# A change to a kernel

A Trainium2 kernel in Tile. Each change is traced through the code before it is run; then its result is given, and at the end why.

## The inputs

The reference program's inputs, by name, type and shape:

~~~text
L0_attn_a_x: float32 [16, 512, 256]
L0_attn_a_Wq: float32 [256, 256]
L0_attn_a_bq: float32 [256]
L0_attn_a_Wk: float32 [256, 256]
L0_attn_a_bk: float32 [256]
L0_attn_a_Wv: float32 [256, 256]
L0_attn_a_bv: float32 [256]
L0_attn_a_Wo: float32 [256, 256]
L0_attn_a_bo: float32 [256]
L0_attn_b_Wqkv: float32 [256, 768]
L0_attn_b_Wout: float32 [256, 256]
L0_attn_b_bout: float32 [256]
L0_ffn_w_gate: int32 [768, 256]
L0_ffn_w_up: int32 [768, 256]
L0_ffn_w_down: int32 [256, 768]
~~~

## The kernel

This version passes the check below.

~~~python
from contextlib import ExitStack
import concourse.bass as bass
import concourse.tile as tile
from concourse import mybir
from concourse.masks import make_identity
from concourse._compat import with_exitstack
F32 = mybir.dt.float32
I32 = mybir.dt.int32
AF = mybir.ActivationFunctionType
ALU = mybir.AluOpType
AX = mybir.AxisListType
PSUM = bass.MemoryType.PSUM
P = 128
S = 512
D = 256
H = 16
DH = 16
FF = 768
NT = S // P
NC = D // P
NF = FF // P
HALF = 32
NG = 4
WIN = P + 2 * HALF
W = NG + WIN
KC = W // 2
STARTS = [min(max(P * t - HALF, 0), S - WIN) for t in range(NT)]
SCALE = 0.25
DEQUANT = 1.0 / 127.0
EPS = 1e-5
MASKED = -1.0e30
C_PAR = 0
C_HEAD = C_PAR + 2
C_PERM = C_HEAD + 8
C_COS = C_PERM + P
C_SIN = C_COS + S
C_MASK = C_SIN + S
C_ALL = C_MASK + NT * W
G_MASK = 0
G_DIAG = G_MASK + NT * W
G_SEL = G_DIAG + D
G_ALL = G_SEL + NG
U = 64
NU = S // U
KP = HALF + S + HALF
B_SLOTS = 150.0
SWAP = [i ^ 1 for i in range(32)]
@with_exitstack
def kernel_body(
    ctx: ExitStack,
    tc: tile.TileContext,
    x: bass.AP,
    wq: bass.AP,
    wk: bass.AP,
    wv: bass.AP,
    wo: bass.AP,
    bqk: bass.AP,
    bv: bass.AP,
    bo: bass.AP,
    wqkv: bass.AP,
    wout: bass.AP,
    bout: bass.AP,
    w_gate: bass.AP,
    w_up: bass.AP,
    w_down: bass.AP,
    c_all: bass.AP,
    c_glob: bass.AP,
    c_spread: bass.AP,
    out: bass.AP,
):
    nc = tc.nc
    B = x.shape[0]
    const = ctx.enter_context(tc.tile_pool(name="const", bufs=1))
    xpool = ctx.enter_context(tc.tile_pool(name="xpool", bufs=3))
    w1 = ctx.enter_context(tc.tile_pool(name="w1", bufs=1))
    w2 = ctx.enter_context(tc.tile_pool(name="w2", bufs=2))
    w3 = ctx.enter_context(tc.tile_pool(name="w3", bufs=3))
    ps_s = ctx.enter_context(tc.tile_pool(name="ps_s", bufs=1, space=PSUM))
    ps_y = ctx.enter_context(tc.tile_pool(name="ps_y", bufs=1, space=PSUM))
    ps_u = ctx.enter_context(tc.tile_pool(name="ps_u", bufs=3, space=PSUM))
    def load_x(b):
        t = xpool.tile([P, NT, D], F32, tag="x", name=f"x_{b}")
        nc.sync.dma_start(t, x[b].rearrange("(t p) d -> p t d", p=P))
        return t
    x_next = load_x(0)
    ident = const.tile([P, P], F32, tag="ident", name="ident")
    make_identity(nc, ident)
    masks = const.tile([P, C_PERM], F32, tag="masks", name="masks")
    nc.scalar.dma_start(masks, c_all[:, 0:C_PERM])
    perm = w1.tile([P, P], F32, tag="db", name="perm")
    nc.scalar.dma_start(perm, c_all[:, C_PERM : C_PERM + P])
    cos = const.tile([P, S], F32, tag="cos", name="cos")
    nc.scalar.dma_start(cos, c_all[:, C_COS : C_COS + S])
    sins = const.tile([P, S], F32, tag="sins", name="sins")
    nc.scalar.dma_start(sins, c_all[:, C_SIN : C_SIN + S])
    cglob = const.tile([H * NG, G_ALL - G_DIAG], F32, tag="cglob", name="cglob")
    nc.scalar.dma_start(cglob, c_glob[:, G_DIAG:G_ALL])
    par_mask = masks[:, C_PAR : C_PAR + 2]
    head_mask = masks[:, C_HEAD : C_HEAD + 8]
    g_diag = cglob[:, 0:D]
    g_sel = cglob[:, D : D + NG]
    def load_w(ap, name, n=NC):
        t = const.tile([P, n, ap.shape[1]], F32, tag=name, name=name)
        nc.sync.dma_start(t, ap.rearrange("(c p) e -> p c e", p=P))
        return t
    wq_sb = load_w(wq, "wq_sb")
    wk_sb = load_w(wk, "wk_sb")
    wv_sb = load_w(wv, "wv_sb")
    wo_sb = load_w(wo, "wo_sb")
    bqk_sb = const.tile([P, 2, NC], F32, tag="bqk_sb", name="bqk_sb")
    nc.scalar.dma_start(bqk_sb, bqk)
    bv_sb = const.tile([P, NC], F32, tag="bv_sb", name="bv_sb")
    nc.scalar.dma_start(bv_sb, bv.rearrange("(c p) -> p c", p=P))
    bias_sb = {}
    for name, ap in (("bo", bo), ("bout", bout)):
        t = const.tile([P, D], F32, tag=name, name=name)
        nc.scalar.dma_start(t, ap.partition_broadcast(P))
        bias_sb[name] = t
    sign = const.tile([P, 1], F32, tag="sign", name="sign")
    nc.vector.tensor_reduce(sign, perm, AX.X, ALU.add, negate=True)
    nc.vector.tensor_scalar(sins, sins, sign, None, ALU.mult)
    mask3 = const.tile([P, 3, P], F32, tag="mask3", name="mask3")
    nc.gpsimd.memset(mask3, 0.0)
    for i in range(2):
        rows = mask3[U * i : U * i + U]
        for low in (True, False):
            nc.gpsimd.affine_select(
                out=rows,
                in_=rows,
                pattern=[[0, 3], [1 if low else -1, P]],
                compare_op=ALU.is_ge,
                fill=MASKED,
                base=0 if low else 2 * HALF,
                channel_multiplier=-1 if low else 1,
            )
    nc.gpsimd.memset(mask3[0:U, 0, 0 : HALF + NG], MASKED)
    nc.gpsimd.memset(mask3[U:P, 2, P - HALF : P], MASKED)
    def dequant(ap, name, n, by):
        raw = w1.tile([P, n, ap.shape[1]], I32, tag="ht", name=f"raw_{name}")
        nc.sync.dma_start(raw, ap.rearrange("(c p) e -> p c e", p=P))
        t = const.tile([P, n, ap.shape[1]], F32, tag=name, name=name)
        nc.vector.tensor_scalar(t, raw, by, None, ALU.mult)
        return t
    wg_sb = dequant(w_gate, "wg_sb", NC, DEQUANT)
    wu_sb = dequant(w_up, "wu_sb", NC, DEQUANT)
    wd_sb = dequant(w_down, "wd_sb", NF, 0.5 * DEQUANT)
    wqkv_sb = load_w(wqkv, "wqkv_sb")
    wout_sb = load_w(wout, "wout_sb")
    neg_half = const.tile([P, NT], F32, tag="neg_half", name="neg_half")
    nc.gpsimd.memset(neg_half, -0.5)
    va = const.tile([P, NT, H // 2, 3, DH], F32, tag="va", name="va")
    vb = const.tile([P, NT, H // 2, 3, DH], F32, tag="vb", name="vb")
    vw = [const.tile([P, NT, H // 2, 3, DH], F32, tag=f"vw{i}", name=f"vw{i}") for i in range(2)]
    kp = const.tile([P, NC, KP], F32, tag="kp", name="kp")
    for t in (va, vb, *vw, kp):
        nc.gpsimd.memset(t, 0.0)
    ps = ps_u.tile([P, S], F32, tag="u", name="ps_bo")
    for kc in range(NC):
        nc.tensor.matmul(
            ps[:, :D],
            bv_sb[:, kc : kc + 1].to_broadcast([P, P]),
            wo_sb[:, kc, :],
            start=(kc == 0),
            stop=(kc == NC - 1),
        )
    nc.vector.tensor_tensor(bias_sb["bo"], bias_sb["bo"], ps[:, :D], ALU.add)
    def layernorm_t(xt, tag):
        stats = w2.tile([P, NT, 6], F32, tag="stats", name=f"stats_{tag}")
        mv = w2.tile([P, NT, 2], F32, tag="mv", name=f"mv_{tag}")
        for t in range(NT):
            nc.vector.bn_stats(stats[:, t, :], xt[:, t, :])
            nc.vector.bn_aggr(mv[:, t, :], stats[:, t, :])
        rstd = w2.tile([P, NT], F32, tag="rstd", name=f"rstd_{tag}")
        nc.gpsimd.tensor_scalar(rstd, mv[:, :, 1], EPS, None, ALU.add)
        nc.gpsimd.tensor_tensor(rstd, rstd, neg_half, ALU.pow)
        xn = w1.tile([P, NT, D], F32, tag="xn", name=f"xn_{tag}")
        for t in range(NT):
            nc.vector.tensor_scalar(
                xn[:, t, :],
                xt[:, t, :],
                mv[:, t, 0:1],
                rstd[:, t : t + 1],
                ALU.subtract,
                ALU.mult,
            )
        xnt = w2.tile([P, NC, S], F32, tag="xnt", name=f"xnt_{tag}")
        for c in range(NC):
            ps = ps_u.tile([P, S], F32, tag="u", name=f"lt_{tag}_{c}")
            for t in range(NT):
                nc.tensor.transpose(
                    ps[:, t * P : (t + 1) * P], xn[:, t, c * P : (c + 1) * P], ident
                )
            if c == 0:
                nc.vector.tensor_copy(xnt[:, c, :], ps)
            else:
                nc.scalar.copy(xnt[:, c, :], ps)
        return xnt
    def add_bias(xt, name):
        nc.gpsimd.tensor_tensor(
            xt, xt, bias_sb[name].unsqueeze(1).to_broadcast([P, NT, D]), ALU.add
        )
    def project_out(xt, t, y_of, w_sb, n, tag):
        po = ps_u.tile([P, S], F32, tag="u", name=f"po_{tag}_{t}")
        for c in range(n):
            nc.tensor.matmul(
                po[:, :D], y_of(c), w_sb[:, c, :], start=(c == 0), stop=(c == n - 1)
            )
        nc.vector.tensor_tensor(xt[:, t, :], xt[:, t, :], po[:, :D], ALU.add)
    def values(dst, xnt, w_sb, lo, tag):
        for t in range(NT):
            ps = ps_u.tile([P, S], F32, tag="u", name=f"psv_{tag}_{t}")
            for kc in range(NC):
                nc.tensor.matmul(
                    ps[:, :D],
                    xnt[:, kc, t * P : (t + 1) * P],
                    w_sb[:, kc, lo : lo + D],
                    start=(kc == 0),
                    stop=(kc == NC - 1),
                )
            src = ps[:, :D].rearrange("p (g two d) -> p g two d", two=2, d=DH)
            if t % 2:
                nc.vector.tensor_copy(dst[:, t, :, 0::2, :], src)
            else:
                nc.scalar.copy(dst[:, t, :, 0::2, :], src)
            yield 0.9
    def channels(xnt, w_sb, lo, tag):
        ps = ps_u.tile([P, S], F32, tag="u", name=f"psc_{tag}")
        for kc in range(NC):
            nc.tensor.matmul(
                ps, w_sb[:, kc, lo : lo + P], xnt[:, kc, :], start=(kc == 0), stop=(kc == NC - 1)
            )
        return ps
    def by_channel(rden, n, pool, tag):
        rdc = pool.tile([P, n, H, DH], F32, tag="xn" if n > 1 else "rdc", name=f"rdc_{tag}")
        nc.gpsimd.tensor_copy(rdc, rden.unsqueeze(3).to_broadcast([P, n, H, DH]))
        return rdc.rearrange("p n h d -> p n (h d)")
    def split_heads(dst, src, oc):
        for par in range(2):
            nc.vector.tensor_scalar(
                dst[:, par, oc, :], src, par_mask[:, par : par + 1], None, ALU.mult
            )
    def window_attention(b, xt):
        xnt = layernorm_t(xt, f"a{b}")
        add_bias(xt, "bo")
        yield 1.0
        q = [w3.tile([P, S], F32, tag="tmp", name=f"q_{b}_{oc}") for oc in range(NC)]
        qp = w1.tile([P, 2, NC, S], F32, tag="qa", name=f"qa_{b}")
        for oc in range(NC):
            ps = channels(xnt, wk_sb, oc * P, f"ka{b}_{oc}")
            nc.scalar.activation(
                kp[:, oc, HALF : HALF + S], ps, AF.Identity, bias=bqk_sb[:, 1, oc : oc + 1]
            )
            ps = channels(xnt, wq_sb, oc * P, f"qa{b}_{oc}")
            nc.scalar.activation(q[oc], ps, AF.Identity, bias=bqk_sb[:, 0, oc : oc + 1])
            split_heads(qp, q[oc], oc)
            yield 3.6
        yield from values(va, xnt, wv_sb, 0, f"a{b}")
        nc.sync.dma_start(vw[0][HALF:P], va[0 : P - HALF])
        nc.sync.dma_start(vw[0][0:HALF, 1:NT], va[P - HALF : P, 0 : NT - 1])
        nc.sync.dma_start(vw[1][0 : P - HALF], va[HALF:P])
        nc.sync.dma_start(vw[1][P - HALF : P, 0 : NT - 1], va[0:HALF, 1:NT])
        kg = w1.tile([P, NC, 8, NG], F32, tag="kg", name=f"kg_{b}")
        for oc in range(NC):
            nc.gpsimd.tensor_tensor(
                kg[:, oc],
                kp[:, oc, HALF : HALF + NG].unsqueeze(1).to_broadcast([P, 8, NG]),
                head_mask.unsqueeze(2).to_broadcast([P, 8, NG]),
                ALU.mult,
            )
        sgp = ps_u.tile([P, NT, H * NG], F32, tag="u", name=f"sgp_{b}")
        for t in range(NT):
            for oc in range(NC):
                nc.tensor.matmul(
                    sgp[:, t, oc * 32 : oc * 32 + 32],
                    q[oc][:, t * P : (t + 1) * P],
                    kg[:, oc],
                    start=True,
                    stop=True,
                )
        sg = w1.tile([P, NT, H, NG], F32, tag="sg", name=f"sg_{b}")
        nc.vector.tensor_copy(sg, sgp.rearrange("p t (h n) -> p t h n", n=NG))
        xg = w1.tile([P, NC, H, NG], F32, tag="xg", name=f"xg_{b}")
        nc.gpsimd.tensor_copy(xg, xnt[:, :, 0:NG].unsqueeze(2).to_broadcast([P, NC, H, NG]))
        vg_ps = ps_u.tile([P, S], F32, tag="u", name=f"vgp_{b}")
        for kc in range(NC):
            nc.tensor.matmul(
                vg_ps[: H * NG, :D],
                xg[:, kc],
                wv_sb[:, kc, :],
                start=(kc == 0),
                stop=(kc == NC - 1),
            )
        vg = w1.tile([H * NG, D], F32, tag="vg", name=f"vg_{b}")
        nc.vector.tensor_tensor(vg, vg_ps[: H * NG, :D], g_diag, ALU.mult)
        yield 1.5
        y_glob = global_queries(b, q)
        yield 3.0
        def scores(t):
            mask = mask3[:, 0 if t == 0 else 2 if t == NT - 1 else 1, :]
            sc = w2.tile([P, NC, 4, 2, P + NG], F32, tag="sc", name=f"sc_{b}_{t}")
            flat = sc.rearrange("p c j two w -> p (c j two) w")
            small = w2.tile([P, 2, H], F32, tag="small", name=f"sm_{b}_{t}")
            rden = w2.tile([P, 1, H], F32, tag="rden_a", name=f"rda_{b}_{t}")
            kept[t] = sc, flat, rden
            nc.vector.tensor_copy(flat[:, :, P:], sg[:, t])
            for jj in (0, 2):
                ps = [
                    ps_u.tile([P, NC, 2, P], F32, tag="u", name=f"sa_{b}_{t}_{jj + i}")
                    for i in range(2)
                ]
                for oc in range(NC):
                    for par in range(2):
                        for half in range(2):
                            for i in range(2):
                                rows = slice(32 * (jj + i), 32 * (jj + i) + 32)
                                u = 2 * t + half
                                nc.tensor.matmul(
                                    ps[i][U * half : U * half + U, oc, par, :],
                                    qp[rows, par, oc, u * U : (u + 1) * U],
                                    kp[rows, oc, u * U : u * U + P],
                                    start=True,
                                    stop=True,
                                )
                for i in range(2):
                    nc.vector.tensor_tensor(
                        sc[:, :, jj + i, :, 0:P],
                        ps[i],
                        mask.unsqueeze(1).unsqueeze(1).to_broadcast([P, NC, 2, P]),
                        ALU.add,
                    )
                for oc in range(NC):
                    part = sc[:, oc, jj : jj + 2].rearrange("p j two w -> p (j two) w")
                    hs = slice(8 * oc + 2 * jj, 8 * oc + 2 * jj + 4)
                    nc.vector.tensor_reduce(small[:, 0, hs], part, AX.X, ALU.max, negate=True)
                    nc.gpsimd.tensor_tensor(
                        part,
                        part,
                        small[:, 0, hs].unsqueeze(2).to_broadcast([P, 4, P + NG]),
                        ALU.add,
                    )
                    nc.scalar.activation(part, part, AF.Exp, scale=SCALE)
                    nc.vector.tensor_reduce(small[:, 1, hs], part, AX.X, ALU.add)
                yield 2.4
            nc.vector.reciprocal(rden[:, 0, :], small[:, 1, :])
        def weighted(t):
            sc, flat, rden = kept.pop(t)
            pg_ps = ps_u.tile([P, S], F32, tag="u", name=f"pgp_{b}_{t}")
            pq = w2.tile([P, H, NG], F32, tag="pq", name=f"pq_{b}_{t}")
            nc.gpsimd.tensor_copy(pq, flat[:, :, P:])
            nc.tensor.transpose(pg_ps[: H * NG, :P], pq.rearrange("p h n -> p (h n)"), ident)
            rdc = by_channel(rden, 1, w1, f"a{b}_{t}")
            for oc in range(NC):
                nc.tensor.transpose(
                    pg_ps[:, (1 + oc) * P : (2 + oc) * P],
                    rdc[:, 0, oc * P : (oc + 1) * P],
                    ident,
                )
            pg = w2.tile([P, 1 + NC, P], F32, tag="pg", name=f"pgs_{b}_{t}")
            nc.vector.tensor_copy(pg[: H * NG, 0, :], pg_ps[: H * NG, :P])
            nc.scalar.copy(pg[:, 1:, :], pg_ps[:, P : 3 * P])
            db = pg[:, 1:, :]
            parts = [(oc, par) for oc in range(NC) for par in range(2)]
            pts = []
            def turn(oc, par):
                ps = ps_u.tile([P, 4, P], F32, tag="u", name=f"tp_{b}_{t}_{oc}_{par}")
                for j in range(4):
                    nc.tensor.transpose(ps[:, j, :], sc[:, oc, j, par, 0:P], ident)
                pt = w3.tile([P, 4, P], F32, tag="pt", name=f"pt_{b}_{t}_{oc}_{par}")
                if par:
                    nc.vector.tensor_copy(pt, ps)
                else:
                    nc.scalar.copy(pt, ps)
                pts.append(pt)
            turn(*parts[0])
            yield 0.8
            y_ps = ps_u.tile([P, NC, P], F32, tag="u", name=f"ya_{b}_{t}")
            for n, (oc, par) in enumerate(parts):
                if n + 1 < len(parts):
                    turn(*parts[n + 1])
                if n == 0:
                    for c in range(NC):
                        nc.tensor.matmul(
                            y_ps[:, c, :],
                            vg[:, c * P : (c + 1) * P],
                            pg[: H * NG, 0, :],
                            start=(c == 0),
                            stop=False,
                            skip_group_check=True,
                        )
                for half in range(2):
                    for j in range(4):
                        nc.tensor.matmul(
                            y_ps[32 * j : 32 * j + 32, oc, U * half : U * half + U],
                            vw[half][:, t, 4 * oc + j, par : par + 2, :],
                            pts[n][:, j, U * half : U * half + U],
                            start=False,
                            stop=True,
                            skip_group_check=True,
                        )
                yield 1.1
            yt = w2.tile([P, NC, P], F32, tag="yta", name=f"yt_{b}_{t}")
            nc.vector.tensor_tensor(yt, y_ps, db, ALU.mult)
            if t == 0:
                nc.scalar.copy(yt[:, :, 0:NG], y_glob)
            kept[t] = yt
        def finish(t):
            yt = kept.pop(t)
            project_out(xt, t, lambda c: yt[:, c, :], wo_sb, NC, f"a{b}")
            yield 0.9
        kept = {}
        yield from scores(0)
        for t in range(NT):
            if t + 1 < NT:
                yield from scores(t + 1)
            yield from weighted(t)
            if t:
                yield from finish(t - 1)
        yield from finish(NT - 1)
    def global_queries(b, q):
        R = H * NG
        qg = w1.tile([P, NC, 8, NG], F32, tag="qg", name=f"qg_{b}")
        ps = ps_u.tile([P, S], F32, tag="u", name=f"gq_{b}")
        for oc in range(NC):
            nc.gpsimd.tensor_tensor(
                qg[:, oc],
                q[oc][:, 0:NG].unsqueeze(1).to_broadcast([P, 8, NG]),
                head_mask.unsqueeze(2).to_broadcast([P, 8, NG]),
                ALU.mult,
            )
            nc.tensor.matmul(
                ps[32 * oc : 32 * oc + 32, :],
                qg[:, oc],
                kp[:, oc, HALF : HALF + S],
                start=True,
                stop=True,
            )
        gp = w3.tile([R, S], F32, tag="tmp", name=f"gp_{b}")
        small = w1.tile([R, 4], F32, tag="gsmall", name=f"gsm_{b}")
        nc.vector.tensor_reduce(small[:, 0:1], ps[:R, :], AX.X, ALU.max)
        nc.vector.tensor_scalar(small[:, 1:2], small[:, 0:1], -SCALE, None, ALU.mult)
        nc.scalar.activation(
            gp, ps[:R, :], AF.Exp, bias=small[:, 1:2], scale=SCALE, accum_out=small[:, 2:3]
        )
        nc.vector.reciprocal(small[:, 3:4], small[:, 2:3])
        tp = ps_u.tile([P, NT, R], F32, tag="u", name=f"tg_{b}")
        for c in range(NT):
            nc.tensor.transpose(tp[:, c, :], gp[:, c * P : (c + 1) * P], ident[:R, :R])
        pg = w1.tile([P, NT, R], F32, tag="pgq", name=f"pgq_{b}")
        nc.scalar.copy(pg, tp)
        og = ps_u.tile([P, S], F32, tag="u", name=f"og_{b}")
        for c in range(NT):
            nc.tensor.matmul(
                og[:R, :D],
                pg[:, c, :],
                va[:, c, :, 0::2, :],
                start=(c == 0),
                stop=(c == NT - 1),
            )
        om = w1.tile([R, D], F32, tag="om", name=f"om_{b}")
        nc.vector.scalar_tensor_tensor(
            om, og[:R, :D], small[:, 3:4], g_diag, ALU.mult, ALU.mult
        )
        yp = ps_u.tile([P, NC, NG], F32, tag="u", name=f"yg_{b}")
        for oc in range(NC):
            nc.tensor.matmul(
                yp[:, oc, :], om[:, oc * P : (oc + 1) * P], g_sel, start=True, stop=True
            )
        yg = w1.tile([P, NC, NG], F32, tag="yg", name=f"ygs_{b}")
        nc.vector.tensor_copy(yg, yp)
        return yg
    def feed_forward(b, xt, tag):
        xnt = layernorm_t(xt, f"{tag}{b}")
        yield 1.0
        ht = w1.tile([P, NF, S], F32, tag="ht", name=f"ht_{tag}{b}")
        for f in range(NF):
            gate = channels(xnt, wg_sb, f * P, f"g{tag}{b}_{f}")
            up = channels(xnt, wu_sb, f * P, f"u{tag}{b}_{f}")
            th = w3.tile([P, S], F32, tag="tmp", name=f"th_{tag}{b}_{f}")
            nc.scalar.activation(th, gate, AF.Tanh, scale=0.5)
            nc.vector.scalar_tensor_tensor(th, th, 1.0, gate, ALU.add, ALU.mult)
            nc.vector.tensor_tensor(ht[:, f, :], th, up, ALU.mult)
            yield 3.5
        for t in range(NT):
            project_out(
                xt, t, lambda c: ht[:, c, t * P : (t + 1) * P], wd_sb, NF, f"{tag}{b}"
            )
            yield 2.6
    def rotary_attention(b, xt):
        xnt = layernorm_t(xt, f"b{b}")
        add_bias(xt, "bout")
        yield 2.0
        yield from values(vb, xnt, wqkv_sb, 2 * D, f"b{b}")
        def rotated(dst, src, tag):
            t1 = w3.tile([P, S], F32, tag="tmpb", name=f"t1_{tag}")
            nc.vector.stream_shuffle(t1, src, SWAP)
            nc.gpsimd.tensor_tensor(dst, src, cos, ALU.mult)
            nc.vector.tensor_tensor(t1, t1, sins, ALU.mult)
            nc.vector.tensor_tensor(dst, dst, t1, ALU.add)
        qp = w1.tile([P, 2, NC, S], F32, tag="qb", name=f"qb_{b}")
        qr = w1.tile([P, 2, NC, S], F32, tag="qr", name=f"qr_{b}")
        kt = w1.tile([P, NC, S], F32, tag="kt", name=f"kt_{b}")
        kr = w1.tile([P, NC, S], F32, tag="kr", name=f"kr_{b}")
        for oc in range(NC):
            qt = w3.tile([P, S], F32, tag="tmpb", name=f"qt_{b}_{oc}")
            qrt = w3.tile([P, S], F32, tag="tmpb", name=f"qrt_{b}_{oc}")
            ps = channels(xnt, wqkv_sb, oc * P, f"qb{b}_{oc}")
            nc.scalar.copy(qt, ps)
            ps = channels(xnt, wqkv_sb, D + oc * P, f"kb{b}_{oc}")
            nc.scalar.copy(kt[:, oc, :], ps)
            split_heads(qp, qt, oc)
            rotated(qrt, qt, f"q{b}_{oc}")
            split_heads(qr, qrt, oc)
            rotated(kr[:, oc, :], kt[:, oc, :], f"k{b}_{oc}")
            yield 6.0
        den = w1.tile([P, NT, H], F32, tag="den", name=f"den_{b}")
        for oc in range(NC):
            for par in range(2):
                for t in range(NT):
                    ps = ps_s.tile([P, 4, S], F32, tag="s", name=f"dn_{b}_{oc}_{par}_{t}")
                    for j in range(4):
                        rows = slice(32 * j, 32 * j + 32)
                        nc.tensor.matmul(
                            ps[:, j, :],
                            qp[rows, par, oc, t * P : (t + 1) * P],
                            kt[rows, oc, :],
                            start=True,
                            stop=True,
                        )
                    for j in range(4):
                        h = 8 * oc + 2 * j + par
                        nc.scalar.activation(
                            ps[:, j, :],
                            ps[:, j, :],
                            AF.Exp,
                            scale=SCALE,
                            accum_out=den[:, t, h : h + 1],
                        )
                    yield 4.6
        rden = w1.tile([P, NT, H], F32, tag="rden", name=f"rden_{b}")
        nc.vector.reciprocal(rden, den)
        db = w1.tile([P, NC, S], F32, tag="db", name=f"db_{b}")
        rdc = by_channel(rden, NT, w1, f"b{b}")
        for oc in range(NC):
            bp = ps_u.tile([P, S], F32, tag="u", name=f"dbp_{b}_{oc}")
            for t in range(NT):
                nc.tensor.transpose(
                    bp[:, t * P : (t + 1) * P], rdc[:, t, oc * P : (oc + 1) * P], ident
                )
            nc.scalar.copy(db[:, oc, :], bp)
        yield 1.0
        yt = db
        for oc in range(NC):
            y_ps = ps_y.tile([P, S], F32, tag="y", name=f"yb_{b}_{oc}")
            for c in range(NT):
                n = S - c * P
                for par in range(2):
                    tag = f"{b}_{oc}_{c}_{par}"
                    ps = ps_s.tile([P, 4, S], F32, tag="s", name=f"nm_{tag}")
                    for j in range(4):
                        rows = slice(32 * j, 32 * j + 32)
                        nc.tensor.matmul(
                            ps[:, j, :n],
                            kr[rows, oc, c * P : (c + 1) * P],
                            qr[rows, par, oc, c * P :],
                            start=True,
                            stop=True,
                        )
                    pt = w2.tile([P, 4, S], F32, tag="ptb", name=f"ptb_{tag}")
                    nc.scalar.activation(pt[:, :, :n], ps[:, :, :n], AF.Exp, scale=SCALE)
                    nc.gpsimd.affine_select(
                        out=pt[:, :, :P],
                        in_=pt[:, :, :P],
                        pattern=[[0, 4], [1, P]],
                        compare_op=ALU.is_ge,
                        fill=0.0,
                        base=0,
                        channel_multiplier=-1,
                    )
                    for j in range(4):
                        rows = slice(32 * j, 32 * j + 32)
                        nc.tensor.matmul(
                            y_ps[rows, c * P :],
                            vb[:, c, 4 * oc + j, par : par + 2, :],
                            pt[:, j, :n],
                            start=(c == 0 and par == 0),
                            stop=(c == NT - 1 and par == 1),
                        )
                    yield 1.0 + 3.4 * n / S
            nc.vector.tensor_tensor(yt[:, oc, :], y_ps, db[:, oc, :], ALU.mult)
        for t in range(NT):
            project_out(
                xt, t, lambda c: yt[:, c, t * P : (t + 1) * P], wout_sb, NC, f"b{b}"
            )
            yield 1.5
    def chain(*parts):
        for p in parts:
            yield from p
    def store(b):
        nc.sync.dma_start(out[b].rearrange("(t p) d -> p t d", p=P), xs[b])
        yield 0.0
    def alone(work):
        return sum(work)
    def side_by_side(first, second, lengths):
        done = [0.0, 0.0]
        streams = [first, second]
        while streams[0] or streams[1]:
            k = 0 if streams[0] and (not streams[1] or done[0] <= done[1]) else 1
            step = next(streams[k], None)
            if step is None:
                streams[k] = None
            else:
                done[k] += step / lengths[k]
    xs = {0: x_next, 1: load_x(1)}
    a_len = alone(window_attention(0, xs[0]))
    f_len = alone(feed_forward(0, xs[0], "f"))
    for b in range(B):
        second, at = [], 0.0
        if b + 1 < B:
            second.append(window_attention(b + 1, xs[b + 1]))
            at += a_len
        if b:
            second += [feed_forward(b - 1, xs[b - 1], "h"), store(b - 1)]
            at += f_len
        if b + 1 < B:
            second.append(feed_forward(b + 1, xs[b + 1], "f"))
            at += f_len
        side_by_side(rotary_attention(b, xs[b]), chain(*second), (B_SLOTS, at))
        if b + 2 < B:
            xs[b + 2] = load_x(b + 2)
    alone(chain(feed_forward(B - 1, xs[B - 1], "h"), store(B - 1)))
def _constants():
    import numpy as np
    p = np.arange(P)
    c_all = np.zeros((P, C_ALL), np.float32)
    for par in range(2):
        c_all[:, C_PAR + par] = (p // DH) % 2 == par
    for h in range(P // DH):
        c_all[:, C_HEAD + h] = p // DH == h
    even = p[p % 2 == 0]
    c_all[even + 1, C_PERM + even] = -1.0
    c_all[even, C_PERM + even + 1] = 1.0
    i = ((p % DH) // 2).astype(np.float32)
    theta = np.power(np.float32(10000.0), np.float32(-2.0) * (i - np.float32(1.0)) / np.float32(DH))
    ang = np.arange(S, dtype=np.float32)[None, :] * theta.astype(np.float32)[:, None]
    c_all[:, C_COS : C_COS + S] = np.cos(ang)
    c_all[:, C_SIN : C_SIN + S] = np.sin(ang)
    c_glob = np.zeros((H * NG, G_ALL), np.float32)
    seen = 0
    for t in range(NT):
        key = STARTS[t] + np.arange(WIN)
        query = P * t + p
        window = np.abs(query[:, None] - key[None, :]) <= HALF
        first = np.broadcast_to(t > 0, (P, NG))
        ok = np.concatenate([first, window | (key < NG)[None, :]], axis=1)
        at = C_MASK + t * W
        c_all[:, at : at + W] = np.where(ok, 0.0, MASKED)
        new = np.concatenate([np.zeros(NG, bool), key >= seen])
        c_glob[:, G_MASK + t * W : G_MASK + (t + 1) * W] = np.where(new, 0.0, MASKED)
        seen = STARTS[t] + WIN
    r = np.arange(H * NG)
    c_glob[:, G_DIAG : G_DIAG + D] = (np.arange(D) // DH)[None, :] == (r // NG)[:, None]
    c_glob[:, G_SEL : G_SEL + NG] = np.arange(NG)[None, :] == (r % NG)[:, None]
    c_spread = (np.arange(D) // DH)[None, :] == np.arange(H)[:, None]
    return c_all, c_glob, c_spread.astype(np.float32)
def kernel(**inputs):
    import numpy as np
    import concourse.bacc as bacc
    from concourse.bass_utils import run_bass_kernel_spmd
    a = {k.removeprefix("L0_"): np.asarray(v) for k, v in inputs.items()}
    c_all, c_glob, c_spread = _constants()
    cols = lambda v: v.reshape(NC, P).T
    sent = {
        "x": a["attn_a_x"],
        "wq": a["attn_a_Wq"].T,
        "wk": a["attn_a_Wk"].T,
        "wv": a["attn_a_Wv"].T,
        "wo": a["attn_a_Wo"].T,
        "bqk": np.stack([cols(a["attn_a_bq"]), cols(a["attn_a_bk"])], axis=1),
        "bv": a["attn_a_bv"],
        "bo": a["attn_a_bo"],
        "wqkv": a["attn_b_Wqkv"],
        "wout": a["attn_b_Wout"],
        "bout": a["attn_b_bout"],
        "w_gate": a["ffn_w_gate"].T,
        "w_up": a["ffn_w_up"].T,
        "w_down": a["ffn_w_down"].T,
        "c_all": c_all,
        "c_glob": c_glob,
        "c_spread": c_spread,
    }
    nc = bacc.Bacc("TRN2", target_bir_lowering=False, num_devices=1)
    arrays, args = {}, []
    for name, v in sent.items():
        v = np.ascontiguousarray(v)
        arrays[f"in_{name}_dram"] = v
        args.append(
            nc.dram_tensor(
                f"in_{name}_dram", v.shape, mybir.dt.from_np(v.dtype), kind="ExternalInput"
            ).ap()
        )
    args.append(
        nc.dram_tensor("out_0_dram", sent["x"].shape, F32, kind="ExternalOutput").ap()
    )
    with tile.TileContext(nc) as tc:
        kernel_body(tc, *args)
    r = run_bass_kernel_spmd(nc, [arrays], core_ids=[0])
    return r.results[0]["out_0_dram"]
~~~

## The check

Each version is built for the chip and then run in the instruction-level simulator with its race detector on. The run must end, and the outputs must be finite and agree with the reference within bounds. A version can fail by a data race, a semaphore race, a deadlock, NaN or inf, wrong values, a read of memory that it has not written, or a refusal by the build. The simulator fills memory that was never written with NaN and refuses most reads of bytes that still belong to an earlier tile. Tile gives a tile its slot at its first write; tiles of one tag take their slots in the order in which the code first writes them, while other ready work may be reordered; a deadlock over slots is found when the kernel is built.

## Change 1, to the kernel above

~~~diff
--- before.py
+++ after.py
@@ -43,7 +43,9 @@
 U = 64
 NU = S // U
 KP = HALF + S + HALF
-B_SLOTS = 150.0
+B_SLOTS = 160.0
+A_WORK = 55.0
+F_WORK = 31.0
 SWAP = [i ^ 1 for i in range(32)]
 @with_exitstack
 def kernel_body(
@@ -164,7 +166,7 @@
             stop=(kc == NC - 1),
         )
     nc.vector.tensor_tensor(bias_sb["bo"], bias_sb["bo"], ps[:, :D], ALU.add)
-    def layernorm_t(xt, tag):
+    def normalize(xt, tag):
         stats = w2.tile([P, NT, 6], F32, tag="stats", name=f"stats_{tag}")
         mv = w2.tile([P, NT, 2], F32, tag="mv", name=f"mv_{tag}")
         for t in range(NT):
@@ -183,6 +185,8 @@
                 ALU.subtract,
                 ALU.mult,
             )
+        return xn
+    def turned(xn, tag):
         xnt = w2.tile([P, NC, S], F32, tag="xnt", name=f"xnt_{tag}")
         for c in range(NC):
             ps = ps_u.tile([P, S], F32, tag="u", name=f"lt_{tag}_{c}")
@@ -230,8 +234,8 @@
                 ps, w_sb[:, kc, lo : lo + P], xnt[:, kc, :], start=(kc == 0), stop=(kc == NC - 1)
             )
         return ps
-    def by_channel(rden, n, pool, tag):
-        rdc = pool.tile([P, n, H, DH], F32, tag="xn" if n > 1 else "rdc", name=f"rdc_{tag}")
+    def by_channel(rden, n, pool, tag, name):
+        rdc = pool.tile([P, n, H, DH], F32, tag=tag, name=name)
         nc.gpsimd.tensor_copy(rdc, rden.unsqueeze(3).to_broadcast([P, n, H, DH]))
         return rdc.rearrange("p n h d -> p n (h d)")
     def split_heads(dst, src, oc):
@@ -239,10 +243,8 @@
             nc.vector.tensor_scalar(
                 dst[:, par, oc, :], src, par_mask[:, par : par + 1], None, ALU.mult
             )
-    def window_attention(b, xt):
-        xnt = layernorm_t(xt, f"a{b}")
+    def window_attention(b, xt, xnt):
         add_bias(xt, "bo")
-        yield 1.0
         q = [w3.tile([P, S], F32, tag="tmp", name=f"q_{b}_{oc}") for oc in range(NC)]
         qp = w1.tile([P, 2, NC, S], F32, tag="qa", name=f"qa_{b}")
         for oc in range(NC):
@@ -292,8 +294,8 @@
             )
         vg = w1.tile([H * NG, D], F32, tag="vg", name=f"vg_{b}")
         nc.vector.tensor_tensor(vg, vg_ps[: H * NG, :D], g_diag, ALU.mult)
-        yield 1.5
-        y_glob = global_queries(b, q)
+        glob = global_queries(b, q)
+        next(glob)
         yield 3.0
         def scores(t):
             mask = mask3[:, 0 if t == 0 else 2 if t == NT - 1 else 1, :]
@@ -342,13 +344,13 @@
                     nc.vector.tensor_reduce(small[:, 1, hs], part, AX.X, ALU.add)
                 yield 2.4
             nc.vector.reciprocal(rden[:, 0, :], small[:, 1, :])
-        def weighted(t):
+        def weighted(t, at_last=None):
             sc, flat, rden = kept.pop(t)
             pg_ps = ps_u.tile([P, S], F32, tag="u", name=f"pgp_{b}_{t}")
             pq = w2.tile([P, H, NG], F32, tag="pq", name=f"pq_{b}_{t}")
             nc.gpsimd.tensor_copy(pq, flat[:, :, P:])
             nc.tensor.transpose(pg_ps[: H * NG, :P], pq.rearrange("p h n -> p (h n)"), ident)
-            rdc = by_channel(rden, 1, w1, f"a{b}_{t}")
+            rdc = by_channel(rden, 1, w1, "rdc", f"rdca_{b}_{t}")
             for oc in range(NC):
                 nc.tensor.transpose(
                     pg_ps[:, (1 + oc) * P : (2 + oc) * P],
@@ -397,11 +399,13 @@
                             stop=True,
                             skip_group_check=True,
                         )
+                if n == 2 and at_last:
+                    at_last()
                 yield 1.1
             yt = w2.tile([P, NC, P], F32, tag="yta", name=f"yt_{b}_{t}")
             nc.vector.tensor_tensor(yt, y_ps, db, ALU.mult)
             if t == 0:
-                nc.scalar.copy(yt[:, :, 0:NG], y_glob)
+                nc.scalar.copy(yt[:, :, 0:NG], kept["glob"])
             kept[t] = yt
         def finish(t):
             yt = kept.pop(t)
@@ -409,9 +413,14 @@
             yield 0.9
         kept = {}
         yield from scores(0)
+        next(glob)
         for t in range(NT):
             if t + 1 < NT:
                 yield from scores(t + 1)
+            if t == 0:
+                next(glob)
+                yield from weighted(0, lambda: kept.update(glob=next(glob)))
+                continue
             yield from weighted(t)
             if t:
                 yield from finish(t - 1)
@@ -442,11 +451,13 @@
             gp, ps[:R, :], AF.Exp, bias=small[:, 1:2], scale=SCALE, accum_out=small[:, 2:3]
         )
         nc.vector.reciprocal(small[:, 3:4], small[:, 2:3])
+        yield
         tp = ps_u.tile([P, NT, R], F32, tag="u", name=f"tg_{b}")
         for c in range(NT):
             nc.tensor.transpose(tp[:, c, :], gp[:, c * P : (c + 1) * P], ident[:R, :R])
         pg = w1.tile([P, NT, R], F32, tag="pgq", name=f"pgq_{b}")
         nc.scalar.copy(pg, tp)
+        yield
         og = ps_u.tile([P, S], F32, tag="u", name=f"og_{b}")
         for c in range(NT):
             nc.tensor.matmul(
@@ -460,6 +471,7 @@
         nc.vector.scalar_tensor_tensor(
             om, og[:R, :D], small[:, 3:4], g_diag, ALU.mult, ALU.mult
         )
+        yield
         yp = ps_u.tile([P, NC, NG], F32, tag="u", name=f"yg_{b}")
         for oc in range(NC):
             nc.tensor.matmul(
@@ -467,26 +479,27 @@
             )
         yg = w1.tile([P, NC, NG], F32, tag="yg", name=f"ygs_{b}")
         nc.vector.tensor_copy(yg, yp)
-        return yg
-    def feed_forward(b, xt, tag):
-        xnt = layernorm_t(xt, f"{tag}{b}")
-        yield 1.0
+        yield yg
+    def feed_forward(b, xt, xnt, tag, between=lambda f: None):
         ht = w1.tile([P, NF, S], F32, tag="ht", name=f"ht_{tag}{b}")
         for f in range(NF):
             gate = channels(xnt, wg_sb, f * P, f"g{tag}{b}_{f}")
-            up = channels(xnt, wu_sb, f * P, f"u{tag}{b}_{f}")
             th = w3.tile([P, S], F32, tag="tmp", name=f"th_{tag}{b}_{f}")
             nc.scalar.activation(th, gate, AF.Tanh, scale=0.5)
             nc.vector.scalar_tensor_tensor(th, th, 1.0, gate, ALU.add, ALU.mult)
+            yield 1.7
+            up = channels(xnt, wu_sb, f * P, f"u{tag}{b}_{f}")
             nc.vector.tensor_tensor(ht[:, f, :], th, up, ALU.mult)
-            yield 3.5
+            between(f)
+            yield 1.7
         for t in range(NT):
             project_out(
                 xt, t, lambda c: ht[:, c, t * P : (t + 1) * P], wd_sb, NF, f"{tag}{b}"
             )
             yield 2.6
-    def rotary_attention(b, xt):
-        xnt = layernorm_t(xt, f"b{b}")
+    def rotary_attention(b, xt, xn):
+        yield 12.0
+        xnt = turned(xn, f"b{b}")
         add_bias(xt, "bout")
         yield 2.0
         yield from values(vb, xnt, wqkv_sb, 2 * D, f"b{b}")
@@ -539,54 +552,68 @@
         rden = w1.tile([P, NT, H], F32, tag="rden", name=f"rden_{b}")
         nc.vector.reciprocal(rden, den)
         db = w1.tile([P, NC, S], F32, tag="db", name=f"db_{b}")
-        rdc = by_channel(rden, NT, w1, f"b{b}")
-        for oc in range(NC):
+        rdc = by_channel(rden, NT, w2, "ptb", f"rdcb_{b}")
+        def turn_den(oc):
             bp = ps_u.tile([P, S], F32, tag="u", name=f"dbp_{b}_{oc}")
             for t in range(NT):
                 nc.tensor.transpose(
                     bp[:, t * P : (t + 1) * P], rdc[:, t, oc * P : (oc + 1) * P], ident
                 )
             nc.scalar.copy(db[:, oc, :], bp)
-        yield 1.0
         yt = db
-        for oc in range(NC):
-            y_ps = ps_y.tile([P, S], F32, tag="y", name=f"yb_{b}_{oc}")
-            for c in range(NT):
-                n = S - c * P
-                for par in range(2):
-                    tag = f"{b}_{oc}_{c}_{par}"
-                    ps = ps_s.tile([P, 4, S], F32, tag="s", name=f"nm_{tag}")
-                    for j in range(4):
-                        rows = slice(32 * j, 32 * j + 32)
-                        nc.tensor.matmul(
-                            ps[:, j, :n],
-                            kr[rows, oc, c * P : (c + 1) * P],
-                            qr[rows, par, oc, c * P :],
-                            start=True,
-                            stop=True,
-                        )
-                    pt = w2.tile([P, 4, S], F32, tag="ptb", name=f"ptb_{tag}")
-                    nc.scalar.activation(pt[:, :, :n], ps[:, :, :n], AF.Exp, scale=SCALE)
-                    nc.gpsimd.affine_select(
-                        out=pt[:, :, :P],
-                        in_=pt[:, :, :P],
-                        pattern=[[0, 4], [1, P]],
-                        compare_op=ALU.is_ge,
-                        fill=0.0,
-                        base=0,
-                        channel_multiplier=-1,
-                    )
-                    for j in range(4):
-                        rows = slice(32 * j, 32 * j + 32)
-                        nc.tensor.matmul(
-                            y_ps[rows, c * P :],
-                            vb[:, c, 4 * oc + j, par : par + 2, :],
-                            pt[:, j, :n],
-                            start=(c == 0 and par == 0),
-                            stop=(c == NT - 1 and par == 1),
-                        )
-                    yield 1.0 + 3.4 * n / S
-            nc.vector.tensor_tensor(yt[:, oc, :], y_ps, db[:, oc, :], ALU.mult)
+        strips = [slice(32 * j, 32 * j + 32) for j in range(4)]
+        y_of = {}
+        def numerators(oc, c, par):
+            n = S - c * P
+            tag = f"{b}_{oc}_{c}_{par}"
+            ps = ps_s.tile([P, 4, S], F32, tag="s", name=f"nm_{tag}")
+            for j, rows in enumerate(strips):
+                nc.tensor.matmul(
+                    ps[:, j, :n],
+                    kr[rows, oc, c * P : (c + 1) * P],
+                    qr[rows, par, oc, c * P :],
+                    start=True,
+                    stop=True,
+                )
+            pt = w2.tile([P, 4, S], F32, tag="ptb", name=f"ptb_{tag}")
+            nc.scalar.activation(pt[:, :, :n], ps[:, :, :n], AF.Exp, scale=SCALE)
+            nc.gpsimd.affine_select(
+                out=pt[:, :, :P],
+                in_=pt[:, :, :P],
+                pattern=[[0, 4], [1, P]],
+                compare_op=ALU.is_ge,
+                fill=0.0,
+                base=0,
+                channel_multiplier=-1,
+            )
+            return pt
+        def products(oc, c, par, pt):
+            n = S - c * P
+            first, last = c == 0 and par == 0, c == NT - 1 and par == 1
+            if first:
+                y_of[oc] = ps_y.tile([P, S], F32, tag="y", name=f"yb_{b}_{oc}")
+            for j, rows in enumerate(strips):
+                nc.tensor.matmul(
+                    y_of[oc][rows, c * P :],
+                    vb[:, c, 4 * oc + j, par : par + 2, :],
+                    pt[:, j, :n],
+                    start=first,
+                    stop=last,
+                )
+            if last:
+                nc.vector.tensor_tensor(yt[:, oc, :], y_of[oc], db[:, oc, :], ALU.mult)
+        groups = [(oc, c, par) for oc in range(NC) for c in range(NT) for par in range(2)]
+        pts = []
+        for i, g in enumerate(groups):
+            if i == 1:
+                turn_den(0)
+                turn_den(1)
+            pts.append(numerators(*g))
+            if i:
+                products(*groups[i - 1], pts[i - 1])
+            yield 1.0 + 3.4 * (S - g[1] * P) / S
+        products(*groups[-1], pts[-1])
+        yield 4.0
         for t in range(NT):
             project_out(
                 xt, t, lambda c: yt[:, c, t * P : (t + 1) * P], wout_sb, NC, f"b{b}"
@@ -599,7 +626,8 @@
         nc.sync.dma_start(out[b].rearrange("(t p) d -> p t d", p=P), xs[b])
         yield 0.0
     def alone(work):
-        return sum(work)
+        for _ in work:
+            pass
     def side_by_side(first, second, lengths):
         done = [0.0, 0.0]
         streams = [first, second]
@@ -611,23 +639,57 @@
             else:
                 done[k] += step / lengths[k]
     xs = {0: x_next, 1: load_x(1)}
-    a_len = alone(window_attention(0, xs[0]))
-    f_len = alone(feed_forward(0, xs[0], "f"))
-    for b in range(B):
-        second, at = [], 0.0
+    xn = {}
+    xnt = {}
+    def norm(stage, b):
+        xn[stage] = normalize(xs[b], f"{stage}{b}")
+    def turn(stage, b):
+        xnt[stage] = turned(xn[stage], f"{stage}{b}")
+    def beside(b):
         if b + 1 < B:
-            second.append(window_attention(b + 1, xs[b + 1]))
-            at += a_len
+            for i, step in enumerate(window_attention(b + 1, xs[b + 1], xnt["a"])):
+                if i == 8 and b:
+                    norm("h", b - 1)
+                if i == 14 and b:
+                    turn("h", b - 1)
+                yield step
+            norm("f", b + 1)
+        elif b:
+            yield 0.1 * F_WORK
+            norm("h", b - 1)
+            turn("h", b - 1)
+        def turn_f(f):
+            if f == 4 and b + 1 < B:
+                turn("f", b + 1)
+        def load_a(f):
+            if b + 2 < B and f == 1:
+                norm("a", b + 2)
+            if b + 2 < B and f == 4:
+                turn("a", b + 2)
         if b:
-            second += [feed_forward(b - 1, xs[b - 1], "h"), store(b - 1)]
-            at += f_len
-        if b + 1 < B:
-            second.append(feed_forward(b + 1, xs[b + 1], "f"))
-            at += f_len
-        side_by_side(rotary_attention(b, xs[b]), chain(*second), (B_SLOTS, at))
+            yield from feed_forward(b - 1, xs[b - 1], xnt["h"], "h", turn_f)
+            yield from store(b - 1)
+        elif b + 1 < B:
+            turn("f", b + 1)
         if b + 2 < B:
             xs[b + 2] = load_x(b + 2)
-    alone(chain(feed_forward(B - 1, xs[B - 1], "h"), store(B - 1)))
+        if b + 1 < B:
+            yield from feed_forward(b + 1, xs[b + 1], xnt["f"], "f", load_a)
+    with tc.manual_schedule(engines={mybir.EngineType.PE}):
+        norm("a", 0)
+        turn("a", 0)
+        alone(window_attention(0, xs[0], xnt["a"]))
+        norm("f", 0)
+        turn("f", 0)
+        norm("a", 1)
+        alone(feed_forward(0, xs[0], xnt["f"], "f", lambda f: f == 4 and turn("a", 1)))
+        for b in range(B):
+            norm("b", b)
+            work = (A_WORK + F_WORK if b + 1 < B else 0.0) + (F_WORK if b else 0.0)
+            side_by_side(rotary_attention(b, xs[b], xn["b"]), beside(b), (B_SLOTS, work))
+        norm("h", B - 1)
+        turn("h", B - 1)
+        alone(chain(feed_forward(B - 1, xs[B - 1], xnt["h"], "h"), store(B - 1)))
 def _constants():
     import numpy as np
     p = np.arange(P)
~~~

### Trace

1. The hunks in order.
 - `B_SLOTS` becomes 160; `A_WORK` is 55 and `F_WORK` is 31.
 - `layernorm_t` splits into `normalize` (writes tag `xn`, w1, one slot) and `turned` (PSUM tag `u`, 3 slots; tag `xnt`, w2, 2 slots).
 - `by_channel` takes its tag and name. The window uses `rdc`, the rotary half uses `ptb` in w2.
 - `window_attention` takes a finished `xnt`. `global_queries` becomes a generator of four parts, the last run from `at_last`.
 - `feed_forward` takes `xnt`, computes `up` after a yield and calls `between(f)`.
 - `rotary_attention` takes `xn`, yields 12.0, then turns.
 - The numerator loop becomes `numerators` and `products`, skewed by one group (tags `s`, `y`, `ptb`, `db`).
 - `beside(b)`, the opening code, the batch loop and the closing code place each `norm` and `turn`, all under `tc.manual_schedule(engines={mybir.EngineType.PE})`.

2. PE order. The body of `manual_schedule` is not printed; its name and argument suggest that TensorE keeps the order of the code while other engines stay scheduled. Tags are first written in code order too. So if every allocation, taken in code order, finds a slot whose earlier readers all stand before it, the code order itself satisfies every wait and no cycle exists. The steps below test that, tag by tag.

3. Tag `xn`, one slot: is some `normalize` written before the previous tile is turned?
 - Opening: norm a0, turn a0, norm f0, turn f0, norm a1, turn a1 at f==4, norm b0.
 - In b=0, rotary yields 12.0, giving 12/160 = 0.075. The second stream has work 86: 3.6 gives 0.042, then 7.2 gives 0.084. Rotary then runs `turned(xn, ...)`. `norm("f", 1)` comes only after the whole window.
 - In a middle b, work is 55+31+31 = 117. The sums 3.6, 7.2, 8.1, 9.0 reach 0.0769 at i=3, so b is turned there, and `norm("h", b - 1)` comes at i==8.
 - h is turned at i==14. Norm f follows the window, turn f is at f==4 of the h pass, norm a is at f==1 of the f pass and turn a at f==4. Then comes the next `norm("b", b)`.
 - Last b: `yield 0.1 * F_WORK` is 3.1/31 = 0.1, above 0.075, so rotary turns b before `norm("h", ...)`.
 Every norm follows the preceding turn.

4. Where does i==14 fall? Window yields are 0 and 1 for oc, 2 to 5 for values, 6 for the 3.0, 7 and 8 for scores(0), 9 and 10 for scores(1), 11 for the first turn, and 12 to 15 for n=0 to 3. So i==14 is after n==2, with `y_ps` holding one `u` slot. `turned` holds one `u` tile at a time and rotary helpers do likewise. Three slots are enough.

5. Tag `xnt`, two slots. During f0, a1 is made (live f0, a1). b0 needs f0 dead, and its pass has ended. In a middle b the tiles a(b+1) and b_b are live, and h arrives at i==14. The last reads of a are the `xg` copy and `values`, both before i=6 yields. So a slot is free.
 f then arrives while h is read. Rotary's reads of b_b end after 12+2+3.6+12 = 29.6, or 0.185, which is 21.6 units of the second stream, and h's pass starts after about 55. a(b+2) arrives while f is live and h is dead. The next b arrives after f's pass. In the last b, h takes the slot of the dead f while b is live. No third live tile appears.

6. Are values normalised before the right updates? `norm("b", b)` reads `xs[b]` after its first feed-forward and before `add_bias(xt, "bout")`. Norm f stands after the window's last `finish`. Norm h(b-1) stands after `side_by_side` of b-1 drained both streams. Norm a(b+2) follows `xs[b + 2] = load_x(b + 2)`. The window adds `bo` only after `xn` was formed, as the old code did. Mathematics is unchanged.

7. Tag `x`, three slots: `load_x(b + 2)` now stands inside `beside`, after `store(b - 1)`. The live tiles are b and b+1; the third slot's store is earlier in code, and Tile makes the load wait for it. At b=0 the third slot is fresh. `xs` is mutated, not rebound.

8. `global_queries`. The first `next` writes `gp` and `small`. The second, after scores(0), transposes `gp` and writes `pg`. The third makes `om`. The fourth, at n==2 of weighted(0), makes `yg` and yields it into `kept["glob"]`, read after n=3. The key exists and the bytes are written.
 Tag `tmp` holds q0, q1 and gp: three slots, and no feed-forward runs until the window ends. `va` is read by `og` before the next window overwrites it. Each PSUM tile of a part is copied out within that part. At n==2, `yp` lives beside `y_ps` and at most one turned tile. The `continue` skips the `yield from weighted(t)` that the branch replaces and the `if t:` that was false anyway.

9. Feed-forward: `gate` is read by the Tanh and by `scalar_tensor_tensor` before the yield, so no `u` slot crosses it. `th` crosses it in `tmp`, which only this stream uses. `ht` is complete at f=5 before `project_out`.

10. Tag `ptb`, two slots of 8 KiB: `rdc` is 4·16·16·4 = 4096 bytes, so it fits. Does it block? At i=0, `rdc` and pt0 fill both slots. At i=1, `turn_den(0)` and `turn_den(1)` read `rdc` before `numerators` needs pt1, which takes its slot; then products(0) frees pt0. At i=2, pt2 takes pt0's slot. Had `turn_den` stood after `numerators`, a cycle would result; it stands before. At i=15 and the trailing call, pt15 is consumed.

11. PSUM in the skewed loop. `s` has one slot of four banks: numerators(i) waits for the Exp of i-1, which needs numerators(i-1) and a `ptb` slot (step 10). `y`: group 7 closes oc 0 and runs the multiply within products(7), at i=8; products(8) opens oc 1 at i=9. Start flags are the old ones: `first` covers columns 0 to 511 of each quadrant, and later c accumulate on written columns. By the Trainium skill (PSUM), `first_mm` clears per bank × quadrant, so the four strips do not disturb each other. The numerators' row tiles write one bank each, so the warning about two row tiles in one bank is met.

12. `db` is first written in `turn_den` at i=1, and read by the multiply at i=8 and i=16's trailing call, hence written. Its slot's former tenants (`perm`, or the last batch's `yt`) have all their reads earlier.

13. Operands: `rdc` on GpSimd is SBUF to SBUF, transposes of fp32 are as before, and the Exp reads PSUM on ScalarE. The inner `turn` of `weighted` shadows the outer name only there. `turn_f` and `load_a` resolve to the outer one. No tag grows, so space is the same.

14. Weighing. The riskiest access is `rdc` in tag `ptb`, closed by `turn_den` ahead of `pts.append(numerators(*g))`. Next is the single `xn` slot, closed by the 12.0 yield against i==8 and 3.1. What remains is the unseen behaviour of `manual_schedule`. Since the code order satisfies all slot waits, the forecast is a pass.

Verdict before the run: it passes the check (chance of passing: 85 in 100).

### Result

The version passed the check. It also gave the right result on a Trainium2 chip.

## Why change 1 passed

A near version deadlocked:

~~~text
DeadlockException: Deadlock detected!
Tile xn_h14_22142 (needed by I-22143, InstTensorScalarPtr from kernel.py::180) is waiting for a slot of tag 'xn' of pool 'w1' (bufs=1); all of that tag's slots are held by xn_b15_22124.
If the tiles on a line above must be live at the same time, raise bufs= for their tag or give some of them another tag.
  line 765, in kernel: with tile.TileContext(nc) as tc:
~~~

From that version to this one:

~~~diff
--- before.py
+++ after.py
@@ -656,4 +656,5 @@
             norm("f", b + 1)
         elif b:
+            yield 0.1 * F_WORK
             norm("h", b - 1)
             turn("h", b - 1)
~~~

The easiest place to break is the single slot of tag `xn` in the last batch, where no window runs beside the rotary half. `side_by_side` first takes rotary's `yield 12.0`, so `done[0]` is 12/160 = 0.075 and `done[1]` is 0. The second stream goes next. In the passing version it meets `yield 0.1 * F_WORK`, 3.1/31 = 0.1, so rotary resumes and writes `turned(xn, ...)`, the last reads of `xn_b15`, before `norm("h", b - 1)`.

Without that line the first `next` of `beside(15)` runs `norm("h", b - 1)` at once. The message says the same: `xn_h14_22142` waits for the slot held by `xn_b15_22124`. Likely the rest of the cycle is the PE order: the transposes of h14, and the feed-forward steps written before rotary resumes, precede those of b15, while b15's free the slot. The message names only the two tiles.

The deciding rule, with the PE order fixed a one-slot tile must be turned before the next tile of its tag is turned, follows from `bufs=1`, the fixed order of first writes, the PE order and the message. The other batches keep it by window steps: b=0 reaches 7.2/86 = 0.084 and a middle batch 9.0/117 = 0.077, both above 0.075, before the next norm.

The trace in hindsight. The forecast was right. Step 3 decided it: it set 3.1/31 = 0.1 against 0.075 for the last batch, the comparison the near version lacked.

Step 5 is false in "Rotary's reads of b_b end after 12+2+3.6+12 = 29.6, or 0.185": the last `channels` reads precede the final `yield 6.0`, so 23.6, or 0.1475, about 17.3 units. Step 12 is false in "i=16's trailing call": the loop ends at i=15.

Steps 2 and 14 rested on the unprinted `manual_schedule`. The pass settles that doubt for this build, and the build found no slot cycle in `ptb`, `u` or `xnt`. Step 10's "Had `turn_den` stood after `numerators`, a cycle would result" does not follow, and was not run: the first TensorE work that waits for pt1 is `numerators` of group 2, whose `s` slot is freed only by the Exp that writes pt1, and it is written an iteration later, so the transposes of `rdc` could still run and free its slot.

To carry over. When two generator streams are interleaved by step weights and share a one-slot tag, work out for the first, a middle and the last batch which stream writes next, and check that the held tile's last reader is written before the next tile of that tag.
